# A change to a kernel

A Trainium2 kernel in raw Bass for eight cores. Each change is traced through the code before it is run; then its result is given, and at the end why.

## The inputs

From the reference program:

~~~python
kernel_name = 'mk_conv_preact_d2_conv_nchw256_r2_b7f186'
~~~

The reference program's inputs, by name, type and shape, before any split over the cores:

~~~text
x: float32 [16, 128, 56, 56]
L0_conv_ke_w: float32 [128, 16, 3, 3]
L0_conv_ke_g: float32 [128]
L0_conv_ke_b: float32 [128]
L0_conv_em1_w: float32 [64, 128, 1, 1]
L0_conv_em1_g: float32 [64]
L0_conv_em1_b: float32 [64]
L0_conv_em2_w: float32 [144, 32, 1, 1]
L0_conv_em2_bias: float32 [144]
L0_conv_gn_g: float32 [144]
L0_conv_gn_b: float32 [144]
L0_conv_c1_w: float32 [128, 64, 1, 1]
L0_conv_c1_g: float32 [128]
L0_conv_c1_b: float32 [128]
L0_conv_bn_g: float32 [128]
L0_conv_bn_b: float32 [128]
L0_conv_se1_w: float32 [64, 128, 1, 1]
L0_conv_se1_bias: float32 [64]
L0_conv_se_g: float32 [64]
L0_conv_se_b: float32 [64]
L0_conv_se2_w: float32 [256, 64, 1, 1]
L0_conv_se2_bias: float32 [256]
L1_conv_offset_w: float32 [18, 128, 3, 3]
L1_conv_offset_b: float32 [18]
L1_conv_deform_w: float32 [128, 128, 3, 3]
L1_conv_gn_gamma: float32 [128]
L1_conv_gn_beta: float32 [128]
~~~

## The kernel

This version passes the check below. Parts that the changes do not touch are left out, as marked.

~~~python
from contextlib import ExitStack
from itertools import groupby
import numpy as np
import concourse.bass as bass
from concourse import mybir
from concourse.alu_op_type import AluOpType as ALU
ACT = mybir.ActivationFunctionType
F32 = mybir.dt.float32
F32R = mybir.dt.float32r
BF16 = mybir.dt.bfloat16
I32 = mybir.dt.int32
C = 128
CORES = 8
IMAGES = 2
HW = 56
PIX = HW * HW
PADW = HW + 2
TAPS = 9
ROWS = 8
CHUNKS = HW // ROWS
CPX = ROWS * HW
EPS = 1e-5
BN_SCALE = float(np.float32(1.0) / np.sqrt(np.float32(1.0 + EPS)))
HID = 64
SP = 8
# ... lines 26 to 29 left out
TILES = (HW - WIN) // TSTEP + 1
EDGE = WIN - REACH - 1
SRC = WIN * WIN
START = [0] + [EDGE + TSTEP * i for i in range(TILES - 2)] + [HW - EDGE]
SIZE = [EDGE] + [TSTEP] * (TILES - 2) + [EDGE]
ORDER = list(range(TILES - 2)) + [TILES - 1, TILES - 2]
AXES = 2
OFFCH = AXES * TAPS
REP = 32
CROWS = 5
OFFK = 3 * REP + CROWS
OFF_ROUNDS = ((0, 1, 2, 3), (4, 5, 6))
QUARTER = 32
QUARTERS = C // QUARTER
COLS = 3
STAGED = COLS * QUARTER
# ... lines 46 to 49 left out
SLOW_SRC = SLOW_ROWS * HW
# ... lines 51 to 82 left out
        rows = range(START[ORDER[s]], START[ORDER[s]] + SIZE[ORDER[s]])
# ... lines 84 to 107 left out
def hats_at(g, t):
# ... lines 109 to 111 left out
    first = [q] if q % (TILES * TAPS) == 0 else []
    return first + ([q + 1] if (q + 1) % (TILES * TAPS) else [])
# ... lines 114 to 124 stand in the diff
    out = []
    if c < CHUNKS:
        out += [("ke", n, c, row) for row in range(COLS)] + [("k", n, c), ("c1", n, c), ("v", n, c)]
# ... lines 128 to 136 left out
def work_order():
    ke = lambda n, c: [("ke", n, c, row) for row in range(COLS)] + [("k", n, c)]
    c1 = lambda n, c: [("c1", n, c), ("v", n, c)]
    em1 = lambda n, c: [("em1", n, c), ("h", n, c)]
    em2 = lambda n, c: [("em2", n, c), ("w_stats", n, c)]
    tap = lambda n, c, *ps: [("tap", n, c, p) for p in ps]
    out = [("x_stats", 0), ("x_mean", 0), ("x_scale", 0), ("x_norm", 0), ("x_stats", 1), ("x_mean", 1), ("x_scale", 1),
           ("keep_clock", 10)]
    for c in range(CHUNKS + 2):
        turn = part_b_pieces(0, c)
        if c == 0:
            turn += [*em1(0, 0), ("keep_clock", 8)]
        elif c == 1:
# ... lines 150 to 158 stand in the diff
        rest += ke(1, s)[:1] if conv else []
        rest += [("w_stats", 1, s - 3)] if s >= 3 else []
        rest += ke(1, s)[1:2] if conv else []
# ... lines 162 to 169 left out
    for u in range(CHUNKS * TAPS):
# ... lines 171 to 174 left out
        while rest and spent * (CHUNKS - 1) * TAPS <= u * total:
            spent += cost.get(rest[0][0], 0)
# ... lines 177 to 187 stand in the diff
        early += [("y_relu", 1, c - 1)] if c else []
    steps = len(OFF_ROUNDS) * TAPS
    for u in range(steps):
# ... lines 191 to 200 stand in the diff
    def at(s, t, *stages):
        beside.setdefault((s, t), []).extend(stages)
    for i in range(len(OFF_ROUNDS)):
# ... lines 204 to 244 left out
ORDER_OF_WORK = work_order()
ORDER_PLACE = {stage: i for i, stage in enumerate(ORDER_OF_WORK)}
SMALLS = ("x_mean", "w_mean", "rows", "hidden", "logits", "x1_mean", "d_mean", "far")
SMALL = {stage: i for i, stage in enumerate(stage for stage in ORDER_OF_WORK if stage[0] in SMALLS)}
ROOTS = ("x_scale", "w_scale", "x1_scale", "d_scale")
ROOT = {stage: i for i, stage in enumerate(stage for stage in ORDER_OF_WORK if stage[0] in ROOTS)}
def bank_uses():
    places, latest, taken, held = {}, {}, {}, set()
    beside_deform = [0]
    def take(use, *banks):
        before = []
        for b in banks:
            if latest.get(b) is not None and latest[b] not in before:
                before.append(latest[b])
            latest[b] = use
            taken[b] = len(places)
        places[use] = banks, before
# ... lines 262 to 264 left out
    def ring(use):
# ... lines 266 to 268 left out
        take(use, b)
        return b
# ... lines 271 to 277 stand in the diff
            take(("c1", *at), 2 if at[0] == 0 else 4)
        elif stage == "em1":
# ... lines 280 to 308 left out
BANKS = bank_uses()
class Steps:
    def __init__(self, sem, per):
        self.sem, self.per = sem, per
    def value(self, image, k):
        return image * self.per + k
def build(nc, dram):
    x_d, out_d = dram["x"], dram["out"]
    ctx = ExitStack()
    with ctx:
        def sb(name, shape, dt=F32, scope=ctx):
            return scope.enter_context(nc.sbuf_tensor(name, shape, dt))
        def sem(name, per=0):
            s = ctx.enter_context(nc.semaphore(name))
            return Steps(s, per)
        ident = sb("ident", [C, C])
        pair_avg = sb("pair_avg", [C, C])
        gsel = sb("gsel_sb", [C, C])
        ones = sb("ones_sb", [C, C])
# ... lines 328 to 334 left out
        inv_hi = sb("inv_hi", [C, TAPS, C], F32R)
        inv_lo = sb("inv_lo", [C, TAPS, C], F32R)
# ... lines 337 to 341 left out
        gn3 = sb("gn3", [C, 3, TAPS])
# ... lines 343 to 350 left out
        y_im = sb("y_im", [C, PIX])
# ... lines 352 to 357 left out
        st = sb("st", [C, CHUNKS, 6])
# ... lines 359 to 370 left out
        gw = sb("gw", [C, 3, TAPS])
        sums = sb("sums", [C, 2, IMAGES, CHUNKS])
        gap = sb("gap", [C, 4])
        att = sb("att", [C, 8])
# ... lines 375 to 385 left out
        S = sb("S", [C, s_edge + s_mid])
# ... lines 387 to 390 left out
        x_of = x_0, x_1
        xp_of = xp_0, xp
        vp_of = vp_0, vp
        h_of = h_0, h_im
        k_of = d_im, k_im
        y_of = xp_0[:].rearrange("p h w -> p (h w)")[:, 0:PIX], y_im
# ... lines 397 to 402 left out
        parts_of = (parts_view(d_im[:, 0:3 * CPX]), parts_view(y_im[:, PIX // 2:PIX // 2 + 3 * CPX]))
        rests_of = tuple(ap.rearrange("p (r q) -> p r q", r=rounds)
# ... lines 405 to 411 stand in the diff
        slow_g = S[0:SLOW_SRC, 0:SLOW_CHUNKS * C].rearrange("p (u c) -> p u c", c=C)
        slow_S = gT[0:SLOW_SRC].rearrange("p j c -> p (j c)")[:, 0:2 * CPX].rearrange("p (a q) -> p a q", a=2)
        pair = [ctx.enter_context(nc.psum_tensor(f"pair{i}", [C, 2, 512], F32)) for i in range(4)]
        bank = [pair[i // 2][:, i % 2, :] for i in range(8)]
        small = bank[7]
# ... lines 417 to 419 left out
        x_in = [[sem(f"x_in_{n}_{i}") for i in range(2)] for n in range(IMAGES)]
        coords_in = sem("coords_in")
        out_stored = sem("out_stored")
        pool_set = sem("pool_set")
        vecs_set = sem("vecs_set")
# ... lines 425 to 434 stand in the diff
        x_moments_ready = sem("x_moments_ready")
        x1_moments_ready = sem("x1_moments_ready")
# ... lines 437 to 452 left out
        h_read = sem("h_read", CHUNKS)
        h_ready = sem("h_ready", CHUNKS)
# ... lines 455 to 472 stand in the diff
        off_rest = sem("off_rest", rounds)
        off_mid = sem("off_mid", rounds)
        off_ready = sem("off_ready", rounds)
# ... lines 476 to 511 left out
            return im[:, t // 3 + c * ROWS:t // 3 + c * ROWS + ROWS, t % 3:t % 3 + HW]
        def chunk(im, c, n=C):
# ... lines 514 to 524 stand in the diff
            assert SIZE[b] == TSTEP or at == 0
            return S[0:SRC, at:at + TAPS * SIZE[b] * HW].rearrange("p (t r w) -> p t r w", t=TAPS, w=HW)
# ... lines 527 to 533 left out
        def part_of(i, p):
            rows = SIZE[band_of(i)]
# ... lines 536 to 551 left out
        def of(n, i):
            first = n % IMAGES * 4 + i
# ... lines 554 to 559 left out
        assert STAGED <= C and NORM_ROWS * NORM_PIECES == HW
        def slow_small(m):
# ... lines 562 to 574 stand in the diff
            def load_x(n):
                for i, (lo, hi) in enumerate(((0, HALF * CPX), (HALF * CPX, PIX))):
                    sp.dma_start(x_of[n][:, lo:hi], x_d[n][:, lo:hi]).then_inc(x_in[n][i].sem, 16)
# ... lines 578 to 633 left out
        def _(pool):
# ... lines 635 to 640 left out
            def root(n, i, kind):
                pool.wait_ge(gn_var.sem, i + 1)
                pool.tensor_tensor(rstd[:, of(n, kind)], var[:, of(n, kind)], half_neg[:], ALU.pow
                                   ).then_inc(gn_rstd.sem, 1)
# ... lines 645 to 658 stand in the diff
                if s == 0 and k == 0:
                    pool.wait_ge(xp1_ready.sem, xp1_ready.value(d + 1, 0))
# ... lines 661 to 664 left out
                for j in range(len(group(k))):
                    last = pool.tensor_copy(
                        win[:, w % 2, j * SRC:(j + 1) * SRC].rearrange("p (r w) -> p r w", w=WIN),
                        xp1_of[d][:, y:y + WIN, x + TSTEP * j:x + TSTEP * j + WIN])
                last.then_inc(win_copied.sem, 1)
            def clear_offsets(n):
# ... lines 671 to 691 stand in the diff
                    offsets_split(pool, pool, *at, parts_of[at[0]], rests_of[at[0]])
                elif stage_name == "r_clear":
# ... lines 694 to 718 left out
        def _(act):
            act.wait_ge(pool_set.sem, N_POOL)
            nc.scalar.activation(idle[:, 0:1], half_neg[:], ACT.Relu)
            def normalise_x(n):
                act.wait_ge(xp_scale.sem, n + 1)
                for rows in (slice(0, FIRST_ROWS[n]), slice(FIRST_ROWS[n], HW)):
                    nc.scalar.activation(inner(xp_of[n])[:, rows, :], rows3(x_of[n][:])[:, rows, :], ACT.Identity,
                                         scale=rstd[:, of(n, GN_X)], bias=shift[:, of(n, 0)]
# ... lines 727 to 732 stand in the diff
                                     ).then_inc(xp1_ready.sem, 1)
            def k_relu(n, c):
# ... lines 735 to 738 left out
                nc.scalar.activation(chunk(k_of[n], c), bank[BANKS["ke", n, c][0][0]][:, 0:CPX], ACT.Relu, scale=bns[:, 0:1],
                                     bias=vec("ke_b"), accum_out=sums[:, 0, n, c:c + 1]).then_inc(k_ready.sem, 1)
            def v_scale(n, c):
# ... lines 742 to 747 stand in the diff
                z = bank[BANKS["em1", n, c][0][0]][:, 0:CPX]
                nc.scalar.activation(chunk(h_of[n], c), z, ACT.Relu, scale=bns[:, 2:3], bias=vec("em1_b"))
                if u >= 2:
                    act.wait_ge(h_ready.sem, u - 1)
# ... lines 752 to 760 stand in the diff
                nc.scalar.activation(chunk(y_of[n], i), chunk(y_of[n], i), ACT.Copy, scale=att[:, 0:1]).then_inc(y_scaled.sem, 1)
            def offsets_first(n, i, place, parts):
                rows = len(OFF_ROUNDS[i]) * REP
# ... lines 764 to 769 stand in the diff
                n = SIZE[b] * SIZE[j]
                act.wait_ge(slot_mm.sem, SLOT["sample", i, k] + 1)
                src = bank[BANKS["sample", i, k][0][0]][:, 0:nt * n].rearrange("p (t q) -> p t q", t=nt)
                at = SIZE[b] * START[j]
                nc.scalar.activation(samples_of(i)[:, t0:t0 + nt, at:at + n], src, ACT.Copy,
                                     scale=1.0 if i < ACT_CUTS else -1.0).then_inc(slot_read.sem, 1)
            def read_conv(i, p):
                b = band_of(i)
                _, n, rows = part_of(i, p)
                got = bank[BANKS["conv", i, p][0][0]][:, 0:n]
                to = rows3(d_of[i // TILES])[:, START[b]:START[b] + rows, :]
# ... lines 781 to 814 left out
            def exponentials(n):
                act.wait_ge(logit_ready.sem, n + 1)
                nc.scalar.activation(att[:, 4:6], att[:, 2:4], ACT.Exp).then_inc(exp_ready.sem, 1)
# ... lines 818 to 821 left out
            for stage_name, *at in ORDER_OF_WORK:
# ... lines 823 to 825 left out
                    k_relu(*at)
                elif stage_name == "v":
# ... lines 828 to 837 stand in the diff
                    normalise_x1(at[0], x_of[at[0]], xp1_of[at[0]])
                elif stage_name == "off_split":
# ... lines 840 to 874 left out
        def _(dve):
# ... lines 876 to 885 left out
            def chain(steps, image, first=0):
                count = [first]
                def link(ins):
                    count[0] += 1
                    ins.then_inc(steps.sem, 1)
                    dve.wait_ge(steps.sem, steps.value(image, count[0]))
                return link
# ... lines 893 to 921 left out
            def h_low(n, c):
                u = n * CHUNKS + c
                dve.wait_ge(h_read.sem, u + 1)
                rest = chunk(h_of[n], c)[HID:C]
                nc.vector.tensor_tensor(rest, h_full[:, u % 2, :], rest, ALU.subtract).then_inc(h_ready.sem, 1)
            def w_stats(n, c):
# ... lines 928 to 930 left out
                nc.vector.bn_stats(st2[:, c, :], bank[second][last_tap, 0:CPX]).then_inc(em2_read.sem, 1)
            def w_moments(n):
# ... lines 933 to 940 left out
                nc.vector.tensor_tensor(mvw2[:, 2:3], mvw2[:, 0:1], mvw2[:, 0:1], ALU.mult).then_inc(w_moments_ready.sem, 1)
            def w_var(n):
                group_var(chain(w_chain, n, 2), n, SMALL["w_mean", n], ROOT["w_scale", n], GN_W)
            def w_scale(n):
                link = chain(w_chain, n, 4)
                j = ROOT["w_scale", n]
                gs, _ = norm_small(j)
                dve.wait_ge(gn_rstd.sem, j + 1)
# ... lines 949 to 973 stand in the diff
                    dve.wait_ge(v_ready.sem, v_ready.value(n, CHUNKS))
# ... lines 975 to 997 stand in the diff
                nc.vector.tensor_reduce(gap[:, 0:1], sums[:, 0, n, :], AX, ALU.add)
                link(nc.vector.tensor_reduce(gap[:, 1:2], sums[:, 1, n, :], AX, ALU.add))
                nc.vector.tensor_scalar(gap[:, 2:3], gap[:, 0:1], gap[:, 1:2], 1.0 / PIX, ALU.add, ALU.mult
                                        ).then_inc(gap_ready.sem, 1)
            def attention_hidden(n):
                i = SMALL["hidden", n]
                dve.wait_ge(small_mm.sem, i + 1)
                nc.vector.tensor_scalar(se_t[:, 0:1], small[0:HID, 0:1], vec("se1_bias", HID), bns[0:HID, 4:5],
                                        ALU.add, ALU.mult).then_inc(small_read.sem, 1)
                dve.wait_ge(small_read.sem, i + 1)
                nc.vector.tensor_scalar(se_t[:, 1:2], se_t[:, 0:1], vec("se_b", HID), 0.0, ALU.add, ALU.max
                                        ).then_inc(t_ready.sem, 1)
            def attention_logits(n):
# ... lines 1011 to 1014 left out
                nc.vector.tensor_tensor(att[:, 0:2], small[:, 0:2], vecs[:, b0:b0 + 2], ALU.add).then_inc(small_read.sem, 1)
                dve.wait_ge(small_read.sem, i + 1)
# ... lines 1017 to 1019 left out
            def attention_weights(n):
                link = chain(att_chain, n, 2)
# ... lines 1022 to 1024 left out
                link(nc.vector.tensor_scalar(att[:, 0:2], att[:, 4:6], att[:, 7:8], None, ALU.mult))
            def x1_sum(n, i):
# ... lines 1027 to 1041 stand in the diff
                gs, _ = norm_small(j)
                group_var(chain(x1_chain, n, 2), n, i, j, GN_X1)
                dve.wait_ge(gn_rstd.sem, j + 1)
                nc.vector.tensor_scalar(shift[:, of(n, 1)], gs[:, 0:1], rstd[:, of(n, GN_X1)], -1.0, ALU.mult, ALU.mult
# ... lines 1046 to 1051 stand in the diff
            def offsets_rest(n, i, place, parts, rests):
                rows = len(OFF_ROUNDS[i]) * REP
                dve.wait_ge(off_hi.sem, off_hi.value(n, i + 1))
                nc.vector.scalar_tensor_tensor(rests[0:rows, i, :], place[0:rows, 0:CPX], vec("offset_b", rows), parts[0:rows, 0, i, :],
                                               ALU.add, ALU.subtract).then_inc(off_rest.sem, 1)
            def offsets_reach(n, i, parts):
                rows = len(OFF_ROUNDS[i]) * REP
# ... lines 1059 to 1061 left out
            def far_most():
# ... lines 1063 to 1067 left out
            def far_flag():
                i = SMALL["far",]
                dve.wait_ge(small_mm.sem, i + 1)
                nc.vector.tensor_copy(flag_f[:], small[0:1, 0:1]).then_inc(small_read.sem, 1)
# ... lines 1072 to 1116 left out
            def d_norm(n, i, j):
                link = chain(d_chain, n, 1)
# ... lines 1119 to 1123 left out
                nc.vector.tensor_tensor(shift[:, of(n, 3)], vec("gn_beta"), tmp, ALU.subtract).then_inc(d_scale.sem, 1)
            def final_sum(n, i):
# ... lines 1126 to 1140 stand in the diff
                    normalise_x1(at[0], x_of[at[0]], xp1_of[at[0]])
                elif stage_name == "x1_scale":
                    x1_scale(*at, SMALL["x1_mean", at[0]], ROOT[here])
# ... lines 1144 to 1150 stand in the diff
                    d_norm(*at, SMALL["d_mean", at[0]], ROOT[here])
                elif stage_name == "finish" and at[0] == IMAGES - 1:
                    final_sum(*at)
            dve.wait_ge(flag_set.sem, 1)
            with dve.If(dve.value_load(flag_i[0:1, 0:1], min_val=0, max_val=C) > 0):
                for m in range(IMAGES):
# ... lines 1157 to 1169 left out
                    for c in range(CHUNKS):
# ... lines 1171 to 1184 left out
                        nc.vector.bn_stats(std[:, c, :], bank[5][:, 0:CPX]).then_inc(slow_stats.sem, 1)
# ... lines 1186 to 1189 left out
        def _(pe):
            mm = nc.tensor.matmul
            def bank_free(*use):
                for kind, *at in BANKS[use][1]:
                    if kind in SMALLS:
                        pe.wait_ge(small_read.sem, SMALL[(kind, *at)] + 1)
                    elif kind == "ke":
                        pe.wait_ge(k_ready.sem, k_ready.value(at[0], at[1] + 1))
                    elif kind == "c1":
                        pe.wait_ge(v_ready.sem, v_ready.value(at[0], at[1] + 1))
                    elif kind == "em1":
                        pe.wait_ge(h_read.sem, h_read.value(at[0], at[1] + 1))
                    elif kind == "em2":
# ... lines 1203 to 1208 stand in the diff
                        pe.wait_ge(p_ready.sem, at[0] + 1)
                    elif kind == "sources":
                        pe.wait_ge(win_read.sem, at[0] + 1)
                    else:
                        pe.wait_ge(slot_read.sem, SLOT[(kind, *at)] + 1)
            def keep_clock(times):
                for _ in range(times):
                    mm(bank[0][:, 0:C], pair_avg[:], pair_avg[:], start=True, stop=True)
            def group_mean(kind, ready, image):
                pe.wait_ge(ready.sem, image + 1)
                mm(small[:, 0:3], pair_avg[:], mv[:, kind, :], start=True, stop=True).then_inc(small_mm.sem, 1)
            def kernel_mean(n):
                pe.wait_ge(w_moments_ready.sem, n + 1)
                mm(small[:, 0:3], gsel[:], mvw[:], start=True, stop=False)
# ... lines 1223 to 1229 stand in the diff
                    bank_free("ke", n, c)
                g = next(i for i, cs in enumerate(KE_GROUPS[n]) if c in cs)
# ... lines 1232 to 1234 left out
                place = bank[BANKS["ke", n, c][0][0]]
                for i in range(QUARTERS):
                    seen = stage[KE_BUFFER[n][g]][:, i, :].rearrange("p (h w) -> p h w", w=PADW)[:, top:top + ROWS, 0:HW]
                    last = mm(place[i * QUARTER:(i + 1) * QUARTER, 0:CPX], ke_w[:, i, row, :], seen,
                              start=row == 0, stop=row == COLS - 1)
                if row == COLS - 1:
                    last.then_inc(ke_mm.sem, 1)
            def c1(n, c):
                bank_free("c1", n, c)
                pe.wait_ge(xp_ready.sem, xp_ready.value(n + 1, 0))
                mm(bank[BANKS["c1", n, c][0][0]][:, 0:CPX], c1_w[:], shifted(xp_of[n], 4, c), start=True, stop=True
                   ).then_inc(c1_mm.sem, 1)
            def em1(n, c):
                bank_free("em1", n, c)
                pe.wait_ge(k_ready.sem, k_ready.value(n, c + 1))
                o = bank[BANKS["em1", n, c][0][0]][:, 0:CPX]
                mm(o, em1_w[:, 0, :], shifted(xp_of[n], 4, c), start=True, stop=False)
                mm(o, em1_w[:, 1, :], chunk(k_of[n], c), start=False, stop=True).then_inc(em1_mm.sem, 1)
            def em2(n, c):
                bank_free("em2", n, c)
                pe.wait_ge(h_ready.sem, h_ready.value(n, c + 1))
                first, second = BANKS["em2", n, c][0]
                for o, cols in ((bank[first][:, 0:CPX], slice(0, C)), (bank[second][last_tap, 0:CPX], slice(C, None))):
                    mm(o, em2_hi[:, cols], chunk(h_of[n], c), start=True, stop=False)
                    last = mm(o, em2_lo[:, cols], chunk(h_of[n], c), start=False, stop=True)
                last.then_inc(em2_mm.sem, 1)
# ... lines 1261 to 1268 stand in the diff
                mm(place, inv_lo[:, TAP_ORDER[p], :], chunk(h_of[n], c), start=False, stop=True).then_inc(we_mm.sem, 1)
            def attention_hidden(n):
                pe.wait_ge(gap_ready.sem, n + 1)
                mm(small[0:HID, 0:1], se1_w[:], gap[:, 2:3], start=True, stop=True).then_inc(small_mm.sem, 1)
            def attention_logits(n):
# ... lines 1274 to 1279 stand in the diff
                for j, c in enumerate(OFF_ROUNDS[i]):
                    last = mm(place[j * REP:(j + 1) * REP, 0:CPX], off_w[:, t, :], shifted(x, t, c),
                              start=t == 0, stop=t == TAPS - 1)
                if t == TAPS - 1:
                    last.then_inc(off_mm.sem, 1)
# ... lines 1285 to 1315 left out
            def step(g, t):
# ... lines 1317 to 1336 left out
                    convolution(*share)
                if g < BANDS and t in WIN_AT:
# ... lines 1339 to 1345 stand in the diff
            for stage_name, *at in ORDER_OF_WORK:
                if (stage_name, *at) == ("off", 0, 0, 0):
# ... lines 1348 to 1414 left out
        first = g * per % QUARTER
# ... lines 1416 to 1418 left out
    em1 = np.zeros((C, 2, HID), f)
# ... lines 1420 to 1496 left out
~~~

## The check

Each version is built for the chip and then run in the instruction-level simulator with its race detector on. The run must end, and the outputs must be finite and agree with the reference within bounds. A version can fail by a data race, a semaphore race, a deadlock, NaN or inf, wrong values, a read of memory that it has not written, or a refusal by the build. The simulator fills memory that was never written with NaN and refuses most reads of bytes that still belong to an earlier tile.

## Change 1, to the kernel above

~~~diff
--- before.py
+++ after.py
@@ -114,11 +114,23 @@
 RING, CONV_WORK = ring_uses()
 SLOT = {use: i for i, use in enumerate(use for step in RING for at in step for use in at)}
 TAP_ORDER = (0, 5, 6, 7, 8, 1, 2, 3, 4)
-PAIR_FIRST, PAIR_SECOND = (1, 3), (2, 4)
-PAIR_ADDED = (3, 5)
-ADDS = TAPS - 1 - len(PAIR_FIRST)
+PAIRS, LAST_PAIRS = ((1, 2, 3), (3, 4, 5)), ((1, 2, 3), (3, 4, 5), (5, 6, 7), (7, 8, 8))
+ADDS = TAPS - 1 - len(PAIRS)
+IMAGE_ADDS = (CHUNKS - 1) * ADDS + TAPS - 1 - len(LAST_PAIRS)
+IMAGE_PAIRS = (CHUNKS - 1) * len(PAIRS) + len(LAST_PAIRS)
+def pairs_of(c):
+    return LAST_PAIRS if c == CHUNKS - 1 else PAIRS
+def second_of(c, p):
+    return next((j for j, pair in enumerate(pairs_of(c)) if pair[1] == p), None)
+def added_at(c):
+    pairs = {first: at for first, _, at in pairs_of(c)}
+    return [(p, pairs.get(p, p)) for p in range(1, TAPS) if second_of(c, p) is None]
+def sums_to(c):
+    return min((c + 1) * ADDS, IMAGE_ADDS)
 EARLY = 3
 BESIDE_OFF = 3
+ROW_BANKS = ((7, 3, 6), (7, 6, 7))
+BY_PE = (1, 3, 5)
 FINISH = CHUNKS
 ACT_CUTS = CHUNKS - EARLY
 def part_b_pieces(n, c):
@@ -150,9 +162,9 @@
             turn = [stage for stage in turn if stage[0] not in ("em1", "h")] + [("x_norm", 1)]
         out += turn
     k = ke(1, 0) + ke(1, 1)
-    out += [("w_moments", 0), *k[0:4], ("w_mean", 0), ("w_var", 0), ("w_scale", 0), ("diag", 0, 0), *c1(1, 0), *k[4:6]]
-    out += [("rows", 0, 0), ("diag", 0, 1), ("weights", 0, 0), *k[6:8], ("rows", 0, 1), ("diag", 0, 2), ("weights", 0, 1)]
-    out += [*c1(1, 1), ("rows", 0, 2), ("weights", 0, 2), *em1(1, 0), ("h_low", 1, 0)]
+    out += [("w_moments", 0), *k[0:4], ("w_mean", 0), ("w_var", 0), ("w_scale", 0), *[("diag", 0, p) for p in range(3)]]
+    out += [*c1(1, 0), *k[4:6], *[("rows", 0, p) for p in range(3)], ("weights", 0, 0), ("weights", 0, 1), ("w_low", 0, 0)]
+    out += [("weights", 0, 2), ("w_low", 0, 1), ("w_low", 0, 2), *k[6:8], *c1(1, 1), *em1(1, 0), ("h_low", 1, 0)]
     rest = []
     for s in range(2, CHUNKS + 2):
         conv, mixed = s < CHUNKS, s <= CHUNKS
@@ -177,11 +189,14 @@
             out += [rest.pop(0)]
     out += [*rest, ("w_stats", 1, CHUNKS - 1)]
     out += [("w_moments", 1), ("w_mean", 1), ("y_relu", 0, CHUNKS - 1), ("gap", 0), ("w_var", 1), ("hidden", 0), ("w_scale", 1)]
-    out += [("logits", 0), ("exp", 0), ("att", 0), ("keep_clock", 30)]
-    out += [("x1_sum", 0, i) for i in range(CHUNKS + 2)]
-    out += [("x1_moments", 0), ("x1_mean", 0), ("keep_clock", 18), ("x1_scale", 0)]
+    out += [("logits", 0), ("exp", 0), ("att", 0), ("keep_clock", 8), ("x1_diag", 0)]
+    out += [("x1_mm", 0, c) for c in BY_PE]
+    for c in range(0, CHUNKS, 2):
+        out += [("x1_dve", 0, c)]
+        out += [("x1_dve", 0, c - 1)] if c else []
+    out += [("x1_moments", 0), ("x1_mean", 0), ("keep_clock", 14), ("x1_scale", 0)]
     out += [("x1_norm", 0, i) for i in range(NORM_PIECES)]
-    out += [("r_clear", 0), ("diag", 1, 0), ("diag", 1, 1), ("diag", 1, 2)]
+    out += [("r_clear", 0), *[("diag", 1, p) for p in range(3)]]
     early = []
     for c in range(EARLY):
         early += tap(1, c, *range(TAPS))
@@ -191,10 +206,11 @@
         i, t = divmod(u, TAPS)
         out += [("off", 0, i, t)]
         if u < BESIDE_OFF:
-            out += [("rows", 1, u), ("weights", 1, u)]
-        else:
-            beside_off = steps - BESIDE_OFF
-            out += early[(u - BESIDE_OFF) * len(early) // beside_off:(u + 1 - BESIDE_OFF) * len(early) // beside_off]
+            out += [("rows", 1, u), ("weights", 1, u), ("w_low", 1, u)]
+        elif u % 2:
+            beside_off = (steps - BESIDE_OFF + 1) // 2
+            v = (u - BESIDE_OFF) // 2
+            out += early[v * len(early) // beside_off:(v + 1) * len(early) // beside_off]
         if t == TAPS - 1:
             out += [("off_split", 0, i)]
     beside = {}
@@ -271,7 +287,9 @@
     step = None
     for stage, *at in ORDER_OF_WORK:
         if stage in SMALLS:
-            take((stage, *at), 7)
+            take((stage, *at), ROW_BANKS[at[0]][at[1]] if stage == "rows" else 7)
+        elif stage == "x1_mm":
+            take((stage, *at), BY_PE.index(at[1]))
         elif stage == "ke" and at[2] == 0:
             take(("ke", *at[:2]), at[1] % 2 if at[0] == 0 else 0)
         elif stage == "c1":
@@ -405,7 +423,7 @@
                          for ap in (d_im[:, 3 * CPX:(3 + rounds) * CPX], k_im[:, 0:rounds * CPX]))
         h_full = y_im[HID:C, 0:2 * CPX].rearrange("p (t q) -> p t q", t=2)
         diag = y_im[:, 2 * CPX:2 * CPX + TAPS * C].rearrange("p (t c) -> p t c", t=TAPS)
-        w_full = y_im[:, 2 * CPX + TAPS * C:2 * CPX + (TAPS + 3) * C].rearrange("p (t c) -> p t c", t=3)
+        w_full = y_im[:, 2 * CPX + TAPS * C:2 * CPX + (TAPS + 6) * C].rearrange("p (b t c) -> p b t c", b=2, t=3)
         slow_x = sampled[:, s_edge:s_edge + CPX]
         slow_y = sampled[:, s_edge + CPX:s_edge + 3 * CPX].rearrange("p (a q) -> p a q", a=2)
         slow_samp = sampled[:, 0:s_edge].rearrange("p (t q) -> p t q", t=TAPS)
@@ -425,10 +443,10 @@
         small_mm = sem("small_mm")
         small_read = sem("small_read")
         x_chain = sem("x_chain", 4)
-        w_chain = sem("w_chain", 7)
+        w_chain = sem("w_chain", 6)
         x1_chain = sem("x1_chain", 4)
-        y_scaled = sem("y_scaled", CHUNKS)
-        x1_part = sem("x1_part", CHUNKS)
+        y_scaled = sem("y_scaled")
+        x1_part = sem("x1_part")
         d_chain = sem("d_chain", 5)
         att_chain = sem("att_chain", 5)
         far_chain = sem("far_chain")
@@ -455,18 +473,23 @@
         em2_mm = sem("em2_mm", CHUNKS)
         em2_read = sem("em2_read", CHUNKS)
         diag_ready = sem("diag_ready", 3)
+        gw_ready = sem("gw_ready")
         w_first = sem("w_first", 3)
         w_ready = sem("w_ready", 3)
         we_mm = sem("we_mm", CHUNKS * TAPS)
         prod_ready = sem("prod_ready", CHUNKS * TAPS)
-        pair_ready = sem("pair_ready", CHUNKS * len(PAIR_ADDED))
-        added = sem("added", CHUNKS * ADDS)
+        pair_ready = sem("pair_ready", IMAGE_PAIRS)
+        added = sem("added", IMAGE_ADDS)
         y_ready = sem("y_ready", CHUNKS)
         gap_ready = sem("gap_ready", 1)
         t_ready = sem("t_ready", 1)
         logit_ready = sem("logit_ready", 1)
         exp_ready = sem("exp_ready", 1)
-        x1_ready = sem("x1_ready", CHUNKS)
+        x1_ready = sem("x1_ready")
+        x1_half = sem("x1_half")
+        x1_mm = sem("x1_mm")
+        x1_kept = sem("x1_kept")
+        att_diag = sem("att_diag")
         r_cleared = sem("r_cleared", 1)
         off_mm = sem("off_mm", rounds)
         off_hi = sem("off_hi", rounds)
@@ -514,11 +537,11 @@
             return im[0:n, c * CPX:(c + 1) * CPX]
         def rows3(ap):
             return ap.rearrange("p (r w) -> p r w", w=HW)
-        PROD_SLOTS = CHUNKS - len(PAIR_ADDED)
+        PROD_SLOTS = CHUNKS - len(PAIRS)
         def prod(n, i):
             return shifted(prod_of[n], 4, i)
-        def add_of(p):
-            return PAIR_FIRST.index(p) if p in PAIR_FIRST else p - 3
+        def add_of(c, p):
+            return [product for product, _ in added_at(c)].index(p)
         def s_of(g):
             b = band_of(g)
             at = 0 if g % 2 == 0 else s_edge
@@ -562,13 +585,16 @@
             return len(SMALL) + 2 * m
         def slow_root(m):
             return len(ROOT) + 2 * m
+        def offsets_third(engine, ops, n, i, parts, rests):
+            rows = len(OFF_ROUNDS[i]) * REP
+            second, third, rest = parts[0:rows, 1, i, :], parts[0:rows, 2, i, :], rests[0:rows, i, :]
+            engine.wait_ge(off_mid.sem, off_mid.value(n, i + 1))
+            ops.tensor_tensor(third, rest, second, ALU.subtract).then_inc(off_ready.sem, 1)
         def offsets_split(engine, ops, n, i, parts, rests):
             rows = len(OFF_ROUNDS[i]) * REP
-            second, third, rest = parts[0:rows, 1, i, :], parts[0:rows, 2, i, :], rests[0:rows, i, :]
             engine.wait_ge(off_rest.sem, off_rest.value(n, i + 1))
-            ops.tensor_copy(second, rest).then_inc(off_mid.sem, 1)
-            engine.wait_ge(off_mid.sem, off_mid.value(n, i + 1))
-            ops.tensor_tensor(third, rest, second, ALU.subtract).then_inc(off_ready.sem, 1)
+            ops.tensor_copy(parts[0:rows, 1, i, :], rests[0:rows, i, :]).then_inc(off_mid.sem, 1)
+            offsets_third(engine, ops, n, i, parts, rests)
         block = ctx.enter_context(nc.Block())
         @block.sync
         def _(sp):
@@ -645,14 +671,22 @@
             def take_wait(i):
                 pool.tensor_tensor(idle[:, i % 4:i % 4 + 1], half_neg[:], half_neg[:], ALU.mult)
             def add(n, c, j):
-                if j < len(PAIR_ADDED):
-                    pool.wait_ge(pair_ready.sem, pair_ready.value(n, c * len(PAIR_ADDED) + j + 1))
+                if j < len(pairs_of(c)):
+                    pool.wait_ge(pair_ready.sem, pair_ready.value(n, c * len(PAIRS) + j + 1))
                 else:
-                    pool.wait_ge(prod_ready.sem, prod_ready.value(n, c * TAPS + j + 4))
+                    pool.wait_ge(prod_ready.sem, prod_ready.value(n, c * TAPS + added_at(c)[j][0] + 1))
                 if j:
                     pool.wait_ge(added.sem, added.value(n, c * ADDS + j))
                 y = rows3(chunk(y_of[n], c))
                 pool.tensor_tensor(y, y, prod(n, (c * ADDS + j) % PROD_SLOTS), ALU.add).then_inc(added.sem, 1)
+            def h_low(n, c, sums):
+                u = n * CHUNKS + c
+                pool.wait_ge(h_read.sem, u + 1)
+                if sums:
+                    pool.wait_ge(added.sem, sums)
+                rest = chunk(h_of[n], c)[HID:C]
+                pool.tensor_tensor(rest, h_full[:, u % 2, :], rest, ALU.subtract).then_inc(h_ready.sem, 1)
+                pool.wait_ge(h_ready.sem, u + 1)
             def windows(g, k):
                 w = WIN_GROUPS * g + k
                 d, s = divmod(g, TILES)
@@ -671,21 +705,24 @@
                 pool.wait_ge(xp1_ready.sem, xp1_ready.value(n + 1, 0))
                 pool.memset(R_of[n][0:3 * REP, :], 0.0).then_inc(r_cleared.sem, 1)
             def x1_first(n, i):
-                pool.wait_ge(y_scaled.sem, y_scaled.value(n, i + 1))
+                pool.wait_ge(y_scaled.sem, i + 1)
                 pool.tensor_tensor(chunk(x_of[n], i), chunk(x_of[n], i), chunk(y_of[n], i), ALU.add).then_inc(x1_part.sem, 1)
             def final_sum(n, i, d, x):
                 pool.wait_ge(d_ready.sem, d_ready.value(n, i + 1))
                 pool.tensor_tensor(chunk(d, i), chunk(d, i), chunk(x, i), ALU.add).then_inc(y2_ready.sem, 1)
+            sums = 0
             kinds = {"x_scale": GN_X, "w_scale": GN_W, "x1_scale": GN_X1, "d_scale": GN_D}
             for stage_name, *at in ORDER_OF_WORK:
                 if stage_name in kinds:
                     root(at[0], ROOT[(stage_name, *at)], kinds[stage_name])
                 elif stage_name == "tap":
                     n, c, p = at
-                    if p in PAIR_ADDED:
-                        add(n, c, PAIR_ADDED.index(p))
-                    if p >= PAIR_ADDED[-1]:
-                        add(n, c, add_of(p))
+                    for j, (_, turn) in enumerate(added_at(c)):
+                        if turn == p:
+                            add(n, c, j)
+                            sums += 1
+                elif stage_name == "h_low" and at[0]:
+                    h_low(*at, sums)
                 elif stage_name == "x1_sum" and at[1] < CHUNKS:
                     x1_first(*at)
                 elif stage_name == "off_split" and at[0]:
@@ -727,6 +764,8 @@
                                          ).then_inc(xp_ready.sem, 1)
             def normalise_x1(n, x, to):
                 act.wait_ge(xp1_scale.sem, n + 1)
+                if n == 0:
+                    act.wait_ge(x1_kept.sem, len(BY_PE))
                 r = slice(0, NORM_ROWS)
                 nc.scalar.activation(inner(to)[:, r, :], rows3(x[:])[:, r, :], ACT.Identity,
                                      scale=rstd[:, of(n, GN_X1)], bias=shift[:, of(n, 1)]
@@ -742,6 +781,15 @@
                 act.wait_ge(c1_mm.sem, c1_mm.value(n, c + 1))
                 nc.scalar.activation(shifted(vp_of[n], 4, c), rows3(bank[BANKS["c1", n, c][0][0]][:, 0:CPX]), ACT.Identity,
                                      scale=bns[:, 1:2], bias=vec("c1_b")).then_inc(v_ready.sem, 1)
+            def w_diag(n, part):
+                if part == 0:
+                    act.wait_ge(gw_ready.sem, n + 1)
+                for t in range(3 * part, 3 * part + 3):
+                    last = nc.scalar.activation(diag[:, t, :], ident[:], ACT.Copy, scale=gw[:, 0, t:t + 1])
+                last.then_inc(diag_ready.sem, 1)
+            def weights_high(n, part):
+                act.wait_ge(small_read.sem, SMALL["rows", n, part] + 1)
+                nc.scalar.activation(inv_hi[:, 3 * part:3 * part + 3, :], w_full[:, part % 2], ACT.Copy).then_inc(w_first.sem, 1)
             def h_relu(n, c):
                 u = n * CHUNKS + c
                 act.wait_ge(em1_mm.sem, u + 1)
@@ -752,9 +800,17 @@
                 nc.scalar.activation(h_full[:, u % 2, :], z[HID:C], ACT.Relu, scale=bns[HID:C, 2:3],
                                      bias=vec("em1_b")[HID:C]).then_inc(h_read.sem, 1)
             def y_relu(n, c):
-                act.wait_ge(added.sem, added.value(n, (c + 1) * ADDS))
+                act.wait_ge(added.sem, added.value(n, sums_to(c)))
                 nc.scalar.activation(chunk(y_of[n], c), chunk(y_of[n], c), ACT.Relu, scale=bns[:, 3:4],
                                      bias=vec("bn_b"), accum_out=sums[:, 1, n, c:c + 1]).then_inc(y_ready.sem, 1)
+            def x1_diag(n):
+                act.wait_ge(att_chain.sem, att_chain.value(n + 1, 0))
+                for j in range(2):
+                    nc.scalar.activation(diag[:, j, :], ident[:], ACT.Copy, scale=att[:, j:j + 1]).then_inc(att_diag.sem, 1)
+            def x1_keep(n, c):
+                i = BY_PE.index(c)
+                act.wait_ge(x1_mm.sem, i + 1)
+                nc.scalar.activation(chunk(x_of[n], c), bank[BANKS["x1_mm", n, c][0][0]][:, 0:CPX], ACT.Copy).then_inc(x1_kept.sem, 1)
             def y_scale(n, i):
                 if i == 0:
                     act.wait_ge(att_chain.sem, att_chain.value(n + 1, 0))
@@ -764,6 +820,9 @@
                 act.wait_ge(off_mm.sem, off_mm.value(n, i + 1))
                 nc.scalar.activation(parts[0:rows, 0, i, :], place[0:rows, 0:CPX], ACT.Identity,
                                      bias=vec("offset_b", rows)).then_inc(off_hi.sem, 1)
+                if n == 0:
+                    act.wait_ge(off_rest.sem, off_rest.value(n, i + 1))
+                    nc.scalar.activation(parts[0:rows, 1, i, :], rests_of[0][0:rows, i, :], ACT.Copy).then_inc(off_mid.sem, 1)
             def read_sample(i, k):
                 b = band_of(i)
                 j, t0, nt = pieces(SIZE[b])[k]
@@ -828,10 +887,18 @@
                     v_scale(*at)
                 elif stage_name == "h":
                     h_relu(*at)
+                elif stage_name == "diag":
+                    w_diag(*at)
+                elif stage_name == "weights":
+                    weights_high(*at)
                 elif stage_name == "y_relu":
                     y_relu(*at)
                 elif stage_name == "exp":
                     exponentials(*at)
+                elif stage_name == "x1_diag":
+                    x1_diag(*at)
+                elif stage_name == "x1_mm":
+                    x1_keep(*at)
                 elif stage_name == "x1_sum" and at[1] < CHUNKS:
                     y_scale(*at)
                 elif stage_name == "x1_norm" and at[1] == 0:
@@ -949,25 +1016,24 @@
                 nc.vector.tensor_scalar(gw[:, 0, :], gn3[:, 0, :], rstd[:, of(n, GN_W)], None, ALU.mult)
                 link(nc.vector.tensor_scalar(gw[:, 2, :], gn3[:, 2, :], gs[:, 0:1], None, ALU.subtract))
                 link(nc.vector.tensor_tensor(gw[:, 2, :], gw[:, 2, :], gw[:, 0, :], ALU.mult))
-                link(nc.vector.tensor_tensor(gw[:, 1, :], gw[:, 2, :], gn3[:, 1, :], ALU.add))
-            def w_diag(n, part):
-                for t in range(3 * part, 3 * part + 3):
-                    last = nc.vector.tensor_scalar(diag[:, t, :], ident[:], gw[:, 0, t:t + 1], None, ALU.mult)
-                last.then_inc(diag_ready.sem, 1)
+                nc.vector.tensor_tensor(gw[:, 1, :], gw[:, 2, :], gn3[:, 1, :], ALU.add).then_inc(gw_ready.sem, 1)
             def weights(n, part):
+                i = SMALL["rows", n, part]
                 taps = slice(3 * part, 3 * part + 3)
-                i = SMALL["rows", n, part]
+                rows = bank[BANKS["rows", n, part][0][0]]
                 dve.wait_ge(small_mm.sem, i + 1)
-                if n or part:
-                    dve.wait_ge(w_ready.sem, w_ready.value(n, part))
+                if n or part >= 2:
+                    dve.wait_ge(w_ready.sem, w_ready.value(n, part - 1))
                 nc.vector.tensor_tensor(
-                    w_full.rearrange("p t (g s) -> p t g s", s=SP), small[:, 0:3 * C].rearrange("p (t g s) -> p t g s", t=3, s=SP),
+                    w_full[:, part % 2].rearrange("p t (g s) -> p t g s", s=SP),
+                    rows[:, 0:3 * C].rearrange("p (t g s) -> p t g s", t=3, s=SP),
                     em2_w[:].rearrange("p (t g) -> p t g", t=TAPS)[:, taps, :].unsqueeze(3).broadcast_to([C, 3, KGROUPS, SP]),
                     ALU.mult).then_inc(small_read.sem, 1)
-                dve.wait_ge(small_read.sem, i + 1)
-                nc.vector.tensor_copy(inv_hi[:, taps, :], w_full).then_inc(w_first.sem, 1)
+            def weights_low(n, part):
+                taps = slice(3 * part, 3 * part + 3)
                 dve.wait_ge(w_first.sem, w_first.value(n, part + 1))
-                nc.vector.tensor_tensor(inv_lo[:, taps, :], w_full, inv_hi[:, taps, :], ALU.subtract).then_inc(w_ready.sem, 1)
+                nc.vector.tensor_tensor(inv_lo[:, taps, :], w_full[:, part % 2], inv_hi[:, taps, :], ALU.subtract
+                                        ).then_inc(w_ready.sem, 1)
             def tap(n, c, p):
                 t, u = TAP_ORDER[p], c * TAPS + p
                 if u == 0:
@@ -975,23 +1041,25 @@
                 dve.wait_ge(we_mm.sem, we_mm.value(n, u + 1))
                 if p == 0:
                     to = rows3(chunk(y_of[n], c))
-                elif p in PAIR_SECOND:
-                    if c:
-                        dve.wait_ge(pair_ready.sem, pair_ready.value(n, (c - 1) * len(PAIR_ADDED) + PAIR_SECOND.index(p) + 1))
-                    to = prod(n, PROD_SLOTS + PAIR_SECOND.index(p))
+                elif second_of(c, p) is not None:
+                    pairs_before = c * len(PAIRS) + second_of(c, p)
+                    if pairs_before >= len(PAIRS):
+                        dve.wait_ge(pair_ready.sem, pair_ready.value(n, pairs_before - len(PAIRS) + 1))
+                    to = prod(n, PROD_SLOTS + pairs_before % len(PAIRS))
                 else:
-                    i = c * ADDS + add_of(p)
+                    i = c * ADDS + add_of(c, p)
                     if i >= PROD_SLOTS:
                         dve.wait_ge(added.sem, added.value(n, i - PROD_SLOTS + 1))
                     to = prod(n, i % PROD_SLOTS)
                 place = bank[BANKS["tap", n, u][0][0]]
                 nc.vector.scalar_tensor_tensor(to, rows3(place[:, 0:CPX]), gw[:, 1, t:t + 1],
                                                shifted(vp_of[n], t, c), ALU.add, ALU.mult).then_inc(prod_ready.sem, 1)
-                if p in PAIR_ADDED:
-                    j = PAIR_ADDED.index(p)
-                    dve.wait_ge(prod_ready.sem, prod_ready.value(n, c * TAPS + PAIR_SECOND[j] + 1))
-                    first = prod(n, (c * ADDS + j) % PROD_SLOTS)
-                    nc.vector.tensor_tensor(first, first, prod(n, PROD_SLOTS + j), ALU.add).then_inc(pair_ready.sem, 1)
+                for j, (first, second, turn) in enumerate(pairs_of(c)):
+                    if turn == p:
+                        dve.wait_ge(prod_ready.sem, prod_ready.value(n, c * TAPS + second + 1))
+                        sum_to = prod(n, (c * ADDS + add_of(c, first)) % PROD_SLOTS)
+                        nc.vector.tensor_tensor(sum_to, sum_to, prod(n, PROD_SLOTS + j % len(PAIRS)), ALU.add
+                                                ).then_inc(pair_ready.sem, 1)
             def attention_gap(n):
                 link = chain(att_chain, n)
                 dve.wait_ge(y_ready.sem, y_ready.value(n, CHUNKS))
@@ -1027,15 +1095,31 @@
                 x = x_of[n]
                 if 1 <= i <= CHUNKS:
                     c = i - 1
-                    dve.wait_ge(x1_part.sem, x1_part.value(n, c + 1))
+                    dve.wait_ge(x1_part.sem, c + 1)
                     nc.vector.scalar_tensor_tensor(chunk(x, c), chunk(k_of[n], c), att[:, 1:2], chunk(x, c), ALU.mult, ALU.add
                                                    ).then_inc(x1_ready.sem, 1)
                 if i >= 2:
                     c = i - 2
-                    dve.wait_ge(x1_ready.sem, x1_ready.value(n, c + 1))
+                    dve.wait_ge(x1_ready.sem, CHUNKS - len(BY_PE) + c + 1)
                     last = nc.vector.bn_stats(st[:, c, :], chunk(x, c))
                     if c == CHUNKS - 1:
                         chain(x1_chain, n)(last)
+            def x1_dve(c):
+                x = x_of[0]
+                if c in BY_PE:
+                    dve.wait_ge(x1_mm.sem, BY_PE.index(c) + 1)
+                    last = nc.vector.bn_stats(st[:, c, :], bank[BANKS["x1_mm", 0, c][0][0]][:, 0:CPX])
+                else:
+                    i = c // 2
+                    nc.vector.scalar_tensor_tensor(chunk(x, c), chunk(y_of[0], c), att[:, 0:1], chunk(x, c), ALU.mult, ALU.add
+                                                   ).then_inc(x1_half.sem, 1)
+                    dve.wait_ge(x1_half.sem, i + 1)
+                    nc.vector.scalar_tensor_tensor(chunk(x, c), chunk(k_of[0], c), att[:, 1:2], chunk(x, c), ALU.mult, ALU.add
+                                                   ).then_inc(x1_ready.sem, 1)
+                    dve.wait_ge(x1_ready.sem, i + 1)
+                    last = nc.vector.bn_stats(st[:, c, :], chunk(x, c))
+                if c == BY_PE[-1]:
+                    chain(x1_chain, 0)(last)
             def x1_moments(n):
                 moments(chain(x1_chain, n, 1), st[:], MV_X1, x1_moments_ready)
             def x1_scale(n, i, j):
@@ -1046,6 +1130,8 @@
                                         ).then_inc(xp1_scale.sem, 1)
             def normalise_x1(n, x, to):
                 dve.wait_ge(xp1_scale.sem, n + 1)
+                if n == 0:
+                    dve.wait_ge(x1_kept.sem, len(BY_PE))
                 r = slice(NORM_ROWS, HW)
                 nc.vector.tensor_scalar(inner(to)[:, r, :], rows3(x[:])[:, r, :], rstd[:, of(n, GN_X1)], shift[:, of(n, 1)],
                                         ALU.mult, ALU.add).then_inc(xp1_ready.sem, 1)
@@ -1126,15 +1212,17 @@
                 d = d_of[n]
                 dve.wait_ge(d_ready.sem, d_ready.value(n, i + 1))
                 nc.vector.tensor_tensor(chunk(d, i), chunk(d, i), chunk(x_of[n], i), ALU.add).then_inc(y2_ready.sem, 1)
-            stages = {"x_stats": x_stats, "x_scale": x_scale, "h_low": h_low, "w_stats": w_stats,
-                      "w_moments": w_moments, "w_var": w_var, "w_scale": w_scale, "diag": w_diag, "weights": weights, "tap": tap,
+            stages = {"x_stats": x_stats, "x_scale": x_scale, "w_stats": w_stats,
+                      "w_moments": w_moments, "w_var": w_var, "w_scale": w_scale, "weights": weights, "w_low": weights_low, "tap": tap,
                       "gap": attention_gap, "hidden": attention_hidden, "logits": attention_logits,
-                      "att": attention_weights, "x1_sum": x1_sum, "x1_moments": x1_moments, "far_most": far_most, "far_flag": far_flag,
+                      "att": attention_weights, "x1_sum": x1_sum, "x1_dve": lambda n, c: x1_dve(c), "x1_moments": x1_moments, "far_most": far_most, "far_flag": far_flag,
                       "step": step, "d_moments": d_moments}
             for stage_name, *at in ORDER_OF_WORK:
                 here = (stage_name, *at)
                 if stage_name in stages:
                     stages[stage_name](*at)
+                elif stage_name == "h_low" and at[0] == 0:
+                    h_low(*at)
                 elif here == ("x_norm", 0):
                     prepare()
                 elif stage_name == "x1_norm" and at[1]:
@@ -1144,7 +1232,7 @@
                 elif stage_name == "off_split":
                     offsets_rest(*at, bank[BANKS[("off", *at)][0][0]], parts_of[at[0]], rests_of[at[0]])
                     if at[0] == 0:
-                        offsets_split(dve, nc.vector, *at, parts_of[0], rests_of[0])
+                        offsets_third(dve, nc.vector, *at, parts_of[0], rests_of[0])
                 elif stage_name == "off_reach":
                     offsets_reach(*at, parts_of[at[0]])
                 elif stage_name == "d_scale":
@@ -1203,6 +1291,9 @@
                         pe.wait_ge(em2_read.sem, em2_read.value(at[0], at[1] + 1))
                     elif kind == "tap":
                         pe.wait_ge(prod_ready.sem, prod_ready.value(at[0], at[1] + 1))
+                    elif kind == "x1_mm":
+                        pe.wait_ge(x1_kept.sem, BY_PE.index(at[1]) + 1)
+                        pe.wait_ge(x1_moments_ready.sem, 1)
                     elif kind == "off":
                         pe.wait_ge(off_rest.sem, off_rest.value(at[0], at[1] + 1))
                     elif kind == "hats":
@@ -1223,7 +1314,8 @@
                 mm(small[:, 0:3], gsel[last_tap], mvw2, start=False, stop=True).then_inc(small_mm.sem, 1)
             def kernel_rows(n, part):
                 pe.wait_ge(diag_ready.sem, diag_ready.value(n, part + 1))
-                mm(small[:, 0:3 * C], ones[:], diag[:, 3 * part:3 * part + 3, :].rearrange("p t c -> p (t c)"), start=True, stop=True
+                place = bank[BANKS["rows", n, part][0][0]]
+                mm(place[:, 0:3 * C], ones[:], diag[:, 3 * part:3 * part + 3, :].rearrange("p t c -> p (t c)"), start=True, stop=True
                    ).then_inc(small_mm.sem, 1)
             def ke(n, c, row):
                 if row == 0:
@@ -1261,8 +1353,9 @@
             def tap(n, c, p):
                 u = c * TAPS + p
                 bank_free("tap", n, u)
+                if u < TAPS:
+                    pe.wait_ge(w_ready.sem, w_ready.value(n, TAP_ORDER[p] // 3 + 1))
                 if u == 0:
-                    pe.wait_ge(w_ready.sem, w_ready.value(n, 3))
                     pe.wait_ge(h_ready.sem, h_ready.value(n, CHUNKS))
                 place = bank[BANKS["tap", n, u][0][0]][:, 0:CPX]
                 mm(place, inv_hi[:, TAP_ORDER[p], :], chunk(h_of[n], c), start=True, stop=False)
@@ -1274,6 +1367,14 @@
                 pe.wait_ge(t_ready.sem, n + 1)
                 mm(small[:, 0:1], se2_w[:, 0, :], se_t[:, 1:2], start=True, stop=True)
                 mm(small[:, 1:2], se2_w[:, 1, :], se_t[:, 1:2], start=True, stop=True).then_inc(small_mm.sem, 1)
+            def x1_sums(n, c):
+                bank_free("x1_mm", n, c)
+                place = bank[BANKS["x1_mm", n, c][0][0]][:, 0:CPX]
+                mm(place, ident[:], chunk(x_of[n], c), start=True, stop=False)
+                pe.wait_ge(att_diag.sem, 1)
+                mm(place, diag[:, 0, :], chunk(y_of[n], c), start=False, stop=False)
+                pe.wait_ge(att_diag.sem, 2)
+                mm(place, diag[:, 1, :], chunk(k_of[n], c), start=False, stop=True).then_inc(x1_mm.sem, 1)
             def offsets(n, i, t, x, place):
                 if i == 0 and t == 0:
                     pe.wait_ge(xp1_ready.sem, xp1_ready.value(n + 1, 0))
@@ -1339,7 +1440,7 @@
                     transposes(g, WIN_AT.index(t))
             stages = {"ke": ke, "c1": c1, "em1": em1, "em2": em2, "rows": kernel_rows, "w_mean": kernel_mean, "tap": tap,
                       "hidden": attention_hidden, "logits": attention_logits, "far": far_count, "step": step,
-                      "keep_clock": keep_clock}
+                      "x1_mm": x1_sums, "keep_clock": keep_clock}
             means = {"x_mean": (MV_X, x_moments_ready), "x1_mean": (MV_X1, x1_moments_ready),
                      "d_mean": (MV_D, d_moments_ready)}
             pe.wait_ge(pair_in.sem, 16)
~~~

### Trace

1. Hunks in order.
- Constants: `PAIRS`, `LAST_PAIRS`, `ADDS`, `ROW_BANKS`, `BY_PE`.
- Order of work: all `diag` then all `rows`, new `w_low`, new `x1_diag`/`x1_mm`/`x1_dve` for image 0, `keep_clock` 8 and 14, early taps on odd `u`.
- `bank_uses`: rows on banks 7,3,6 and 7,6,7; `x1_mm` on banks 0,1,2.
- `w_full`: two buffers in `y_im`.
- Semaphores: `gw_ready`, `x1_half`, `x1_mm`, `x1_kept`, `att_diag`; new strides.
- Pool: new `add`, and `h_low` for image 1.
- ACT: `w_diag`, `weights_high`, `x1_diag`, `x1_keep`, and the second offset part.
- DVE: `weights_low`, pair code, `x1_dve`.
- PE: rows place, per-part `w_ready` waits, `x1_sums`, `bank_free` for `x1_mm`.

2. Pair counts. An ordinary chunk gives `added_at` = (1,3),(3,5),(5,5),(6,6),(7,7),(8,8), which is six and equals `ADDS` = 8-2. The last chunk gives (1,3),(3,5),(5,7),(7,8), which is four. So `IMAGE_ADDS` = 36+4 = 40 and `IMAGE_PAIRS` = 12+4 = 16. `sums_to(6)` = min(42,40) = 40. These agree.

3. Product slots. `PROD_SLOTS` = 5. At c=0, p=1 takes slot 0, p=2 takes slot 5, p=3 takes slot 1 and p=4 takes slot 6. The pair at turn 3 waits `prod_ready` for p=2, then adds slot 5 into slot 0. At c=6, the third pair (5,6,7) has `pairs_before` = 14 and waits `pair_ready` 13, the pair that last read slot 5. Its first has i=38 and waits `added` 34, which frees slot 3. Does the (7,8,8) pair deadlock? DVE writes both products before adding, and Pool adds at turn 8 after `pair_ready` 16. No cycle arises.

4. Pool `h_low`. The local `sums` is an integer; the printed Pool lines never use the tensor of that name. Could Pool's eighth `h_ready` increment overtake DVE's seventh? PE issues `em2(0,6)`, which waits `h_ready` 7, in the image 0 turns, before `em1(1,0)`. ACT then needs `em1_mm` 8 before `h_read` 8, and Pool waits `h_read` 8. The change of incrementing engine is ordered. Both SBUF operands are legal for Pool.

5. Weights. `w_full` ends at column 2*448+15*128 = 2816, inside 3136. DVE writes part 0, part 1, then `w_low` 0, then part 2 after `w_ready` 1. That `w_low` had waited `w_first` 1, so ACT has finished reading buffer 0. ACT waits `small_read` before reading `w_full`. For image 1, `weights(1,0)` reuses buffer 0, whose ACT read was waited for by `w_low(0,2)` through `w_first` 3. PE taps wait `w_ready` 1,2,3,3,3,1,1,1,2, matching the tap's part each time. `rows(0,1)` on bank 3 depends on the dispatcher lines after 1348, which are left out.

6. `gw` and `diag`. `w_diag` waits `gw_ready` n+1, incremented by the last in-order DVE instruction of `w_scale`. `x1_diag` overwrites two diagonals after attention of image 0, long after the row matmuls. `diag(1,0)` on ACT follows `x1_keep` 5, which waited `x1_mm` 3, so PE has read the attention diagonals.

7. Offset parts. For image 0, ACT writes part 1 after `off_rest` and increments `off_mid`; DVE's `offsets_third` waits `off_mid`. Closed by that wait.

8. Image 0 sums. DVE order is 0,2,1,4,3,6,5. `x1_ready` gets 4 increments there, and image 1 waits `CHUNKS - len(BY_PE) + c + 1` = 5 first. `y_scaled` and `x1_part` are now used by image 1 only and start at 1. Counts agree. `x1_keep` overwrites `x` only after all three matmuls have completed.

9. Who reads bank 0 after `x1_mm(0,1)`? Two engines:
 - ACT: `act.wait_ge(x1_mm.sem, i + 1)`, then a Copy from the bank.
 - DVE: `dve.wait_ge(x1_mm.sem, BY_PE.index(c) + 1)`, then `bn_stats` of the same bank.
 Both pass on `x1_mm` 1, and neither waits for the other. The Trainium skill's PSUM page states that two different engines accessing one bank and quadrant together collide, ScalarE read against VectorE read included. DVE may still be on chunks 0 and 2 when ACT copies chunk 1, so overlap there depends on timing. Chunks 3 (bank 1) and 5 (bank 2) have the same missing edge.

10. What writes bank 0 next? The order runs `("x1_moments", 0), ("x1_mean", 0), ("keep_clock", 14)`. `keep_clock` does `mm(bank[0][:, 0:C], pair_avg[:], pair_avg[:], start=True, stop=True)` with no wait and no `bank_free`. Before it, `group_mean` waits `x1_moments_ready`, a DVE increment. That covers DVE's `bn_stats` reads. Does it cover ACT's read in `x1_keep(0,1)`? Completion of that read is signalled by `x1_kept` 1. In the printed code `x1_kept` is waited for by `bank_free` of a later user, and by both `normalise_x1` functions, which run after `xp1_scale`. DVE's `x1_dve` waits only `x1_mm`, `x1_half`, `x1_ready` and, through `chain`, its own `x1_chain`. `x1_mean` itself uses bank 7, so its own predecessors do not bring in `x1_kept`. The body of `moments` is left out, but its printed arguments carry no `x1_kept`.

11. Was the earlier `keep_clock` safe? The 8 turns after `em1(0,0)` follow a wait on `k_ready` 1, the reader of bank 0. The old 18 followed `x1_mean` when bank 0 had no ACT reader in this phase. The new 8 precede `x1_mm` and follow `logits`, whose chain covers the read of bank 0 by `w_stats`. Only the 14 are exposed: a PE write of bank 0 columns 0:128 against an ACT read of columns 0:448, with no semaphore path from the read to the write.

12. `bank_free` for kind `x1_mm` waits both `x1_kept` and `x1_moments_ready`, so the later image 1 taps need both readers done. `keep_clock` bypasses that table, having no `take`. In time the copy probably ends well before the 14 matmuls, so values are probably right; the missing order exists on every schedule.

13. Ranking. Earliest is the unordered ACT and DVE reading of banks 0 to 2, whose overlap is possible rather than certain. Next is the structural write-after-read gap on bank 0 between `x1_keep(0,1)` and `keep_clock(14)`. Both are PSUM accesses that nothing orders. No deadlock, bad count or illegal operand was found in the printed lines. The expected outcome is a data race report on a PSUM bank; the remaining doubt is whether the detector objects when the accesses do not overlap in time.

Verdict before the run: it fails with a data race (chance of passing: 32 in 100).

### Result

The version failed with a data race.

~~~text
PsumBankConflict: PSUM bank conflict (core 0): Activation READ(pair0) and the earlier DVE READ(pair0) both use PSUM bank 0, partitions 0-31, and nothing orders them: the earlier instruction is DVE instruction #206 and engine Activation is only synchronized with DVE instructions through #199.
Prior Instruction I-10692 : DVE BNStats wait:S[x1_mm]>=1 out=[dt.float32@st_set+6:[[42, 128], [1, 6]]] in=[dt.float32@pair0_set:[[1024, 128], [1, 448]]] 
Current Instruction I-1246 : ACT Activation wait:S[x1_mm]>=1 out=[dt.float32@x_0_set+448:[[3136, 128], [1, 448]]] in=[dt.float32@pair0_set:[[1024, 128], [1, 448]], 0, 1, 0] func=ActivationFunctionType.Copy  update:S[x1_kept]++1
~~~

## Trying a fix

Step 9 found it: ACT's Copy I-1246 and DVE's BNStats I-10692 both wait only `x1_mm` >= 1 and read bank 0. A repair can order the two readers; putting DVE after `x1_kept` also closes step 10's gap, since `x1_moments_ready` then carries ACT's reads to `keep_clock`.

~~~diff
--- before.py
+++ after.py
@@ -1108,5 +1108,5 @@
                 x = x_of[0]
                 if c in BY_PE:
-                    dve.wait_ge(x1_mm.sem, BY_PE.index(c) + 1)
+                    dve.wait_ge(x1_kept.sem, BY_PE.index(c) + 1)
                     last = nc.vector.bn_stats(st[:, c, :], bank[BANKS["x1_mm", 0, c][0][0]][:, 0:CPX])
                 else:
~~~

`x1_keep` waits `x1_mm` before it increments `x1_kept`, so DVE is still behind the matmuls and now behind ACT's read, for chunks 1, 3 and 5. `group_mean` waits `x1_moments_ready`, so the 14 `keep_clock` matmuls follow both readers. Counts 1 to 3 match, and ACT's three copies wait on no later DVE work, so no cycle arises. No space is added. The remaining risk is another fault hidden behind this one, in left-out lines or the rearranged weights. Chance of passing: 85 in 100.

The patched version passed the check.

The run confirms that a wait of DVE on `x1_kept` is enough for the check; the patched version was not run on a chip. The patch cures the fault. It gives up the overlap of each bank's statistics with ACT's copy, and no part of the change. That it also closes the `keep_clock` gap rests on the code, since no run reported that gap. The `x1_kept` waits in `bank_free` and in DVE's `normalise_x1` are now implied.

## Why change 1 failed

The rule that decides the case is in the message and on the Trainium skill's PSUM page: two engines that use one bank and quadrant must be ordered, reads against reads included. Before the change these lines needed no such order, because image 0's sums were formed and measured in SBUF and no bank held them.

On a chip, overlap would raise `PSUM_COLLISION` and mostly return wrong read data. Whether the two reads overlap depends on timing (not run).

The trace in hindsight. The forecast was right, and step 9 decided it. Steps 10 and 11 name a second fault, the unordered `keep_clock` 14 write against ACT's copy. No run shows it in the failing version. Step 5 is false in its list of PE waits: `TAP_ORDER[p] // 3 + 1` gives 1,2,3,3,3,1,1,2,2, not 1,2,3,3,3,1,1,1,2, because p=7 is tap 3, which belongs to part 1. The code waits for each tap's own part, so the conclusion of that step holds. Step 5 left bank 3's dispatch to lines left out, and step 10 rested partly on the unprinted body of `moments`. The result settles the doubt in step 13: the detector objects to a missing order.

To carry over. When a change lets two engines use one PSUM bank and quadrant, look for a wait or a chain of waits that puts one use after the other, even where both only read; a shared wait on the matmul's semaphore orders neither against the other.
